# A change to a kernel

A Trainium2 kernel in Tile. Each change is traced through the code before it is run; then its result is given, and at the end why.

## The inputs

The reference program's inputs, by name, type and shape:

~~~text
L0_attn_hidden_states: float32 [8, 512, 256]
L0_attn_attention_mask: float32 [4, 256]
L0_attn_rel_embeddings: float32 [128, 256]
L0_attn_Wq: float32 [256, 256]
L0_attn_bq: float32 [256]
L0_attn_Wk: float32 [256, 256]
L0_attn_bk: float32 [256]
L0_attn_Wv: float32 [256, 256]
L0_attn_bv: float32 [256]
L0_attn_Wo: float32 [256, 256]
L0_attn_bo: float32 [256]
L0_attn_ln_scale: float32 [256]
L0_attn_ln_bias: float32 [256]
L0_ffn_W1: float32 [1024, 256]
L0_ffn_b1: float32 [1024]
L0_ffn_W2: float32 [256, 1024]
L0_ffn_b2: float32 [256]
L0_ffn_scale: float32 []
L1_attn_Wqkv: float32 [768, 256]
L1_attn_bqkv: float32 [768]
L1_attn_Wproj: float32 [256, 256]
L1_attn_bproj: float32 [256]
L1_ffn_router_weight: float32 [32, 256]
L1_ffn_router_bias: float32 [32]
L1_ffn_gate_w: float32 [32, 128, 256]
L1_ffn_up_w: float32 [32, 128, 256]
L1_ffn_down_w: float32 [32, 256, 128]
L1_ffn_shared_gate_w: float32 [256, 256]
L1_ffn_shared_up_w: float32 [256, 256]
L1_ffn_shared_down_w: float32 [256, 256]
~~~

## The kernel

This version passes the check below. Parts that the changes do not touch are left out, as marked.

~~~python
from collections import deque
from contextlib import ExitStack
from functools import partial
import numpy as np
import concourse.bass as bass
import concourse.tile as tile
from concourse import mybir
from concourse._compat import with_exitstack
from concourse.masks import make_identity
F32 = mybir.dt.float32
I32 = mybir.dt.int32
U32 = mybir.dt.uint32
AF = mybir.ActivationFunctionType
ALU = mybir.AluOpType
AX = mybir.AxisListType
PSUM = bass.MemoryType.PSUM
DRAM = bass.MemoryType.DRAM
P = 128
B, S, H = 8, 512, 256
NT = S // P
# ... lines 21 to 28 stand in the diff
NE = 32
TOPK = 4
ROUTE_SCALE = 2.5
LOW = -3.0e38
NTOK = B * S
NB = B * NT
NS = NTOK * TOPK // P + NE
ROW = 264
def _batch_norm_stats(nc, pool, tiles, eps, mhalf):
    n = len(tiles)
    mv = pool.tile([P, n, 2], F32, tag=f"mv{n}", name="mv")
    for i, t in enumerate(tiles):
        st = pool.tile([P, 6], F32, tag="bnst", name="st", bufs=4)
        nc.vector.bn_stats(st, t)
        nc.vector.bn_aggr(mv[:, i, :], st)
    var = pool.tile([P, n], F32, tag=f"var{n}", name="var")
    nc.vector.tensor_scalar(var, mv[:, :, 1], eps, None, ALU.add)
# ... lines 46 to 48 left out
def _normalize(nc, out, x, mv, rstd, i):
    nc.vector.tensor_scalar(out, x, mv[:, i, 0:1], rstd[:, i : i + 1], ALU.subtract, ALU.mult)
class _Evacuate:
    def __init__(self, nc, pattern="av"):
        self.nc, self.pattern, self.n = nc, pattern, 0
    def __call__(self, out, in_):
        on = self.pattern[self.n % len(self.pattern)]
        self.n += 1
        if on == "a":
            self.nc.scalar.copy(out, in_)
        else:
            self.nc.vector.tensor_copy(out, in_)
def _transpose_rows(nc, psum, evac, outT, tiles, ident):
    n = len(tiles)
    for k in range(NK):
        pt = psum.tile([P, S], F32, tag="misc", name="pt")
        for i, t in enumerate(tiles):
            nc.tensor.transpose(pt[:, i * P : (i + 1) * P], t[:, k * P : (k + 1) * P], ident)
        evac(outT[:, k, :], pt[:, : n * P])
def _l0_attention(nc, tc, a, x, ident, mhalf):
# ... lines 69 to 133 stand in the diff
                    _normalize(nc, xn[:, t, :], x[b][:, t, :], mv, rstd, t)
            def turn(k):
                pt = ps_m.tile([P, S], F32, tag="misc", name="pt")
# ... lines 137 to 155 stand in the diff
                    nc.tensor.matmul(
                        pv[:, :H], xnT[:, k, t * P : (t + 1) * P], wv[:, k, :], start=k == 0, stop=k == NK - 1
                    )
                nc.vector.tensor_tensor(
                    v[:, t, :, :HD],
                    pv[:, :H].rearrange("p (h d) -> p h d", d=HD),
# ... lines 162 to 277 stand in the diff
            def norm():
                mv, rstd = _batch_norm_stats(nc, sb, [xn[:, t, :] for t in range(NT)], 1e-7, mhalf)
                for t in range(NT):
                    _normalize(nc, xn[:, t, :], xn[:, t, :], mv, rstd, t)
                    nc.gpsimd.tensor_tensor(xn[:, t, :], xn[:, t, :], rows["ln_scale"], ALU.mult)
# ... lines 283 to 357 stand in the diff
        wp = pool("f_w", 1)
        sb = pool("f_sb", 2)
        ps_h = pool("f_psh", 3, space=PSUM)
        ps_o = pool("f_pso", 2, space=PSUM)
        ps_m = pool("f_psm", 3, space=PSUM)
        evac = _Evacuate(nc)
        w1 = wp.tile([P, NK, FF], F32, tag="w1", name="w1")
        w2 = wp.tile([P, NF, H], F32, tag="w2", name="w2")
        nc.sync.dma_start(w1, a["w1T"].rearrange("(k p) m -> p k m", p=P))
        nc.sync.dma_start(w2, a["w2T"].rearrange("(k p) m -> p k m", p=P))
        b1 = wp.tile([P, NF], F32, tag="b1", name="b1")
        nc.scalar.dma_start(b1, a["b1_col"])
        b2 = wp.tile([P, H], F32, tag="b2", name="b2")
        nc.scalar.dma_start(b2, a["b2"].partition_broadcast(P))
        scale = wp.tile([P, 1], F32, tag="scale", name="scale")
        nc.scalar.dma_start(scale, a["lora_scale"].partition_broadcast(P))
# ... lines 374 to 377 left out
        own = wp.tile([16, 4], F32, tag="own", name="own")
        nc.scalar.dma_start(own, a["own"])
        empty = wp.tile([P, ROW], F32, tag="empty", name="empty")
        nc.gpsimd.memset(empty, 0.0)
        fill = nc.sync.dma_start(
            rows.rearrange("(s p) c -> p s c", p=P), empty.unsqueeze(1).to_broadcast([P, NS, ROW])
# ... lines 384 to 386 left out
        with nc.allow_non_contiguous_dma(reason="a column of rows"):
            numbers = nc.sync.dma_start(
                rows.rearrange("(s p) c -> p s c", p=P)[:, :, H : H + 1].bitcast(I32), spare.unsqueeze(2)
            )
        few = []
        for n in range(2):
# ... lines 393 to 396 left out
            for t in tiles.values():
                nc.gpsimd.memset(t, 0.0)
            few.append(tiles)
        for b in range(B):
            ev1, ev2, gather1, gather2 = few[b % 2].values()
            mv, rstd = _batch_norm_stats(nc, sb, [x[b][:, t, :] for t in range(NT)], 1e-5, mhalf)
            xn = sb.tile([P, NT, H], F32, tag="xn", name="xn")
            for t in range(NT):
                _normalize(nc, xn[:, t, :], x[b][:, t, :], mv, rstd, t)
            xnT = sb.tile([P, NK, S], F32, tag="xnT", name="xnT")
            _transpose_rows(nc, ps_m, evac, xnT, [xn[:, t, :] for t in range(NT)], ident)
            pe1 = ps_m.tile([P, S], F32, tag="misc", name="pe1")
            nc.tensor.matmul(pe1[:4, :H], pick1, xn[:, 0, :], start=True, stop=True)
            nc.vector.scalar_tensor_tensor(
                ev1[:4],
                pe1[:4, :H].unsqueeze(1).to_broadcast([4, 4, H]),
                scale[:4],
                own[:4].unsqueeze(2).to_broadcast([4, 4, H]),
                ALU.mult,
                ALU.mult,
            )
            pe2 = ps_m.tile([P, S], F32, tag="misc", name="pe2")
            for r in range(4):
                nc.tensor.matmul(
                    pe2[:16, :64],
                    pick2[:, r, :],
                    xn[:, 0, :].rearrange("p (a r) -> p r a", r=4)[:, r, :],
# ... lines 424 to 426 left out
            nc.vector.scalar_tensor_tensor(
                ev2[:16],
                pe2[:16, :64].unsqueeze(1).to_broadcast([16, 4, 64]),
                scale[:16],
                own.unsqueeze(2).to_broadcast([16, 4, 64]),
                ALU.mult,
                ALU.mult,
# ... lines 434 to 436 left out
            nc.gpsimd.tensor_copy(odd2[:, :, 12:16], xnT[:, :, 10:17:2])
            pt = ps_m.tile([P, S], F32, tag="misc", name="ptl")
            for k in range(NK):
                nc.tensor.matmul(pt[:4, :], xnT[:, k, 2:9:2], xnT[:, k, :], start=k == 0, stop=k == NK - 1)
# ... lines 441 to 443 left out
            for f in range(NF):
                fs = slice(f * P, (f + 1) * P)
                ph = ps_h.tile([P, S], F32, tag="psh", name="ph")
                for k in range(NK):
                    nc.tensor.matmul(ph, w1[:, k, fs], xnT[:, k, :], start=k == 0, stop=False)
                nc.tensor.matmul(ph, ev1f[:, fs], gather1, start=False, stop=True)
                nc.scalar.activation(hT[:, f, :], ph, AF.Gelu, bias=b1[:, f : f + 1])
            pu = ps_m.tile([P, S], F32, tag="misc", name="pu")
# ... lines 452 to 461 left out
            for t in range(NT):
                ts = slice(t * P, (t + 1) * P)
                po = ps_o.tile([P, S], F32, tag="pso", name="po")
                for f in range(NF):
                    nc.tensor.matmul(po[:, :H], hT[:, f, ts], w2[:, f, :], start=f == 0, stop=False)
                nc.tensor.matmul(
                    po[:, :H], gather2[:, ts], ev2.rearrange("p i a -> p (i a)"), start=False, stop=True
                )
                nc.gpsimd.tensor_tensor(x[b][:, t, :], x[b][:, t, :], b2, ALU.add)
                nc.vector.tensor_tensor(x[b][:, t, :], x[b][:, t, :], po[:, :H], ALU.add)
        return fill, numbers
def _l1_attention(nc, tc, a, x, ident, mhalf):
    seen = [4] * 4 + [8] * 4
    with ExitStack() as ctx:
        pool = lambda name, bufs, **kw: ctx.enter_context(tc.tile_pool(name=name, bufs=bufs, **kw))
        wp = pool("b_w", 1)
        sb = pool("b_sb", 2)
        ps_q = pool("b_psq", 4, space=PSUM)
        ps_m = pool("b_psm", 3, space=PSUM)
        evac = _Evacuate(nc, "a")
# ... lines 482 to 487 left out
        nc.scalar.dma_start(bqkv, a["bqkv"].partition_broadcast(P))
        nc.scalar.dma_start(bproj, a["bproj"].partition_broadcast(P))
        def tokens(t):
            mv, rstd = _batch_norm_stats(nc, sb, [x[n][:, t, :] for n in range(B)], 1e-5, mhalf)
            qkv = sb.tile([P, B, 3 * H], F32, tag="qkv", name="qkv")
            for n in range(B):
                xl = sb.tile([P, H], F32, tag="xl", name="xl", bufs=3)
                _normalize(nc, xl, x[n][:, t, :], mv, rstd, n)
                xlT = sb.tile([P, NK, P], F32, tag="xlT", name="xlT", bufs=3)
                pt = ps_m.tile([P, S], F32, tag="misc", name="pt")
# ... lines 498 to 500 left out
                for c0, c1 in ((0, 2 * H), (2 * H, 3 * H)):
                    pq = ps_q.tile([P, S], F32, tag="psq", name="pq")
# ... lines 503 to 508 left out
        def mix(t, qkv):
            sc = sb.tile([P, B, 8, NH], F32, tag="sc", name="sc")
            for n in range(B):
                m = seen[n]
                prod = sb.tile([P, 8, H], F32, tag="prod", name="prod")
# ... lines 514 to 526 left out
            for n0, m in ((0, 4), (4, 8)):
# ... lines 528 to 534 left out
                total = sb.tile([P, 4, NH], F32, tag="total", name="total")
                nc.vector.tensor_reduce(total, s.rearrange("p n m h -> p n h m"), AX.X, ALU.add)
                rec = sb.tile([P, 4, NH], F32, tag="rec", name="rec")
# ... lines 538 to 540 left out
            for n in range(B):
                m = seen[n]
                prod = sb.tile([P, 8, H], F32, tag="prodv", name="prodv")
# ... lines 544 to 553 left out
                pt = ps_m.tile([P, S], F32, tag="misc", name="pt2")
# ... lines 555 to 557 left out
                pp = ps_m.tile([P, S], F32, tag="misc", name="pp")
# ... lines 559 to 568 left out
def _l1_ffn(nc, tc, a, x, out, ident, mhalf, rows, results, filled):
    with ExitStack() as ctx:
        pool = lambda name, bufs, **kw: ctx.enter_context(tc.tile_pool(name=name, bufs=bufs, **kw))
        wp = pool("m_w", 1)
        sb = pool("m_sb", 2)
        ps_g = pool("m_psg", 4, space=PSUM)
        ps_o = pool("m_pso", 2, space=PSUM)
        ps_m = pool("m_psm", 2, space=PSUM)
        evac = _Evacuate(nc)
# ... lines 578 to 583 left out
        rb, before = consts["router_bias"], consts["before"]
        dest = wp.tile([P, NB, TOPK], I32, tag="dest", name="dest")
        nc.sync.dma_start(dest, a["dest"])
        earlier = wp.tile([P, P], F32, tag="earlier", name="earlier")
        nc.sync.dma_start(earlier, a["earlier"])
        ones = wp.tile([P, P], F32, tag="ones", name="ones")
# ... lines 590 to 596 left out
        def route(b):
            mv, rstd = _batch_norm_stats(nc, sb, [x[b][:, t, :] for t in range(NT)], 1e-5, mhalf)
            xn = [payload[NT * b + t] for t in range(NT)]
# ... lines 600 to 604 left out
            pl = ps_m.tile([P, NT, NE], F32, tag="misc", name="pl")
# ... lines 606 to 610 left out
            scores = sb.tile([P, NT, NE], F32, tag="scores", name="scores")
# ... lines 612 to 623 left out
            same = sb.tile([P, NT, 4, 4], F32, tag="same", name="same")
# ... lines 625 to 657 left out
            total = sb.tile([P, NT], F32, tag="total", name="total")
# ... lines 659 to 664 left out
        for half in range(2):
# ... lines 666 to 673 left out
        def hidden(b, half):
            gate, up, _ = shared[half]
# ... lines 676 to 685 left out
        def add_shared(b, hids):
            for t in range(NT):
                po = ps_o.tile([P, S], F32, tag="pso", name="po")
# ... lines 689 to 701 left out
        def placed():
            n = wp.tile([P, NE], F32, tag="n", name="n")
            pn = ps_m.tile([P, S], F32, tag="misc", name="pn")
            nc.tensor.matmul(pn[:, :NE], ones, past[:, NB, :], start=True, stop=True)
            nc.vector.tensor_copy(n, pn[:, :NE])
            wide = wp.tile([P, NE, NE], F32, tag="wide", name="wide")
# ... lines 708 to 725 left out
            half = NB // 2
            for h in range(2):
                ts = slice(h * half, (h + 1) * half)
                pk = ps_m.tile([P, S], F32, tag="misc", name="pk")
# ... lines 730 to 741 left out
            slot = wp.tile([P, NB, TOPK], I32, tag="slot", name="slot")
            nc.vector.tensor_scalar(slot, top[:, :, :TOPK], 1.0, None, ALU.subtract)
            ws = wp.tile([P, TOPK, NB], F32, tag="ws", name="ws")
            for k in range(TOPK):
                eq = sb.tile([P, NB, NE], F32, tag="eq", name="eq")
                nc.vector.tensor_tensor(eq, key, top[:, :, k : k + 1].to_broadcast([P, NB, NE]), ALU.is_equal)
                nc.vector.tensor_tensor(eq, eq, wt, ALU.mult)
                nc.vector.tensor_reduce(ws[:, k, :], eq, AX.X, ALU.add)
            far = wp.tile([P, NS, NE], F32, tag="far", name="far")
            nc.vector.tensor_tensor(
                far,
                consts["tiles"].unsqueeze(2).to_broadcast([P, NS, NE]),
                behind.unsqueeze(1).to_broadcast([P, NS, NE]),
# ... lines 755 to 757 left out
            nc.vector.tensor_reduce(expert, far, AX.X, ALU.add)
# ... lines 759 to 761 left out
        slot, ws, expert = placed()
        scattered = {"rows": [], "results": []}
        def after(ins, others):
            info = mybir.DependencyInfo(mybir.DependencyClass.Sync, mybir.DependencyReason.DATA)
            for o in others:
                tc.add_manual_dep(ins.ins, o.ins.name, info, reason="rows of DRAM")
        def disjoint(ins, group):
# ... lines 769 to 772 left out
            scattered[group].append(ins)
        for k in range(TOPK):
            for t in range(NB):
# ... lines 776 to 778 left out
                disjoint(
                    nc.gpsimd.indirect_dma_start(
                        rows,
                        bass.IndirectOffsetOnAxis(ap=slot[:, t, k : k + 1].bitcast(U32), axis=0),
# ... lines 783 to 788 left out
        def fetch(s):
            w = sb.tile([P, 3 * H], F32, tag="w", name="w", bufs=6)
            e = nc.sync.value_load(expert[0:1, s : s + 1], min_val=0, max_val=NE - 1)
            nc.sync.dma_start(w, a["experts"][bass.ds(e, 1)].rearrange("e p c -> (e p) c"))
            r = sb.tile([P, ROW], F32, tag="r", name="r", bufs=8)
# ... lines 794 to 796 left out
        def spread(r):
            pt = ps_m.tile([P, S], F32, tag="misc", name="ptr")
            for k in range(NK):
                nc.tensor.transpose(pt[:, k * P : (k + 1) * P], r[:, k * P : (k + 1) * P], ident)
            rT = sb.tile([P, H], F32, tag="rT", name="rT", bufs=3)
            nc.vector.tensor_copy(rT, pt[:, :H])
            return rT
        def expert_hidden(w, rT):
# ... lines 805 to 814 left out
            act = sb.tile([P, P], F32, tag="acte", name="acte", bufs=3)
            nc.scalar.activation(act, pg[:, :P], AF.Silu)
            hid = sb.tile([P, P], F32, tag="hide", name="hide", bufs=3)
            nc.vector.tensor_tensor(hid, act, pg[:, P : 2 * P], ALU.mult)
            return hid
        def send(w, r, hid):
            po = ps_o.tile([P, S], F32, tag="pso", name="poe")
            nc.tensor.matmul(po[:, :H], hid, w[:, 2 * H :], start=True, stop=True)
            y = sb.tile([P, H], F32, tag="y", name="y", bufs=4)
            nc.scalar.activation(y, po[:, :H], AF.Copy, scale=r[:, H + 1 : H + 2])
            disjoint(
                nc.gpsimd.indirect_dma_start(
                    results,
                    bass.IndirectOffsetOnAxis(ap=r[:, H : H + 1].bitcast(U32), axis=0),
# ... lines 829 to 835 left out
        with tc.manual_schedule():
            tiles = {s: fetch(s) for s in range(AHEAD)}
            turned = {s: spread(tiles[s][1]) for s in range(2)}
            hid = expert_hidden(tiles[0][0], turned.pop(0))
            for s in range(NS):
                if s + AHEAD < NS:
                    tiles[s + AHEAD] = fetch(s + AHEAD)
                if s + 2 < NS:
                    turned[s + 2] = spread(tiles[s + 2][1])
                ahead = expert_hidden(tiles[s + 1][0], turned.pop(s + 1)) if s + 1 < NS else None
                send(*tiles.pop(s), hid)
                hid = ahead
        for b in range(B):
            for t in range(NT):
                i = NT * b + t
                z = sb.tile([P, TOPK, H], F32, tag="z", name="z", bufs=3)
# ... lines 852 to 856 left out
                nc.gpsimd.tensor_tensor(z[:, 3, :], z[:, 3, :], z[:, 2, :], ALU.add)
                for k in (0, 1, 3):
                    nc.vector.tensor_tensor(x[b][:, t, :], x[b][:, t, :], z[:, k, :], ALU.add)
            nc.sync.dma_start(out[b].rearrange("(t p) c -> p t c", p=P), x[b])
@with_exitstack
def decoder_kernel(ctx: ExitStack, tc: tile.TileContext, a: dict, out: bass.AP):
    nc = tc.nc
    keep = ctx.enter_context(tc.tile_pool(name="keep", bufs=1))
    x = []
    for b in range(B):
        t = keep.tile([P, NT, H], F32, tag=f"x{b}", name=f"x{b}")
        nc.sync.dma_start(t, a["x"][b].rearrange("(t p) c -> p t c", p=P))
        x.append(t)
    ident = keep.tile([P, P], F32, tag="ident", name="ident")
    make_identity(nc, ident)
    mhalf = keep.tile([P, 8], F32, tag="mhalf", name="mhalf")
    nc.gpsimd.memset(mhalf, -0.5)
    dram = ctx.enter_context(tc.tile_pool(name="sorted", bufs=1, space=DRAM))
    rows = dram.tile([NS * P, ROW], F32, tag="rows", name="rows")
    results = dram.tile([(NTOK * TOPK + NS * P), H], F32, tag="results", name="results")
    _l0_attention(nc, tc, a, x, ident, mhalf)
    filled = _l0_ffn(nc, tc, a, x, ident, mhalf, rows)
    _l1_attention(nc, tc, a, x, ident, mhalf)
    _l1_ffn(nc, tc, a, x, out, ident, mhalf, rows, results, filled)
def _buckets(r):
    d = np.abs(r)
    d = np.where(d < 32, 31, d)
# ... lines 884 to 900 stand in the diff
    pick2 = np.zeros((P, 4, 16), np.float32)
    for q in range(4):
        pick2[9 + 2 * i, q, 4 * q + i] = 1.0
    own = np.tile(np.eye(4, dtype=np.float32), (4, 1))
# ... lines 905 to 912 stand in the diff
        "before": before,
        "lower": np.tril(np.ones((NE, NE), np.float32), -1),
        "starts": (P * np.arange(NE)).astype(np.float32),
        "tiles": np.arange(NS).astype(np.float32),
        "earlier": np.triu(np.ones((P, P), np.float32), 1),
        "dest": (
            (P * np.arange(NB)[None, :, None] + m[:, None, None]) * TOPK + np.arange(TOPK)
        ).astype(np.int32),
        "spare": (NTOK * TOPK + P * np.arange(NS)[None, :] + m[:, None]).astype(np.int32),
    }
def _spread(w):
    out = np.zeros((*w.shape[:-1], NH, 32), w.dtype)
    out[..., :HD] = w.reshape(*w.shape[:-1], NH, HD)
    return out.reshape(*w.shape[:-1], NH * 32)
def _experts(gate, up, down):
    halves = lambda w: w.transpose(0, 2, 1).reshape(NE, NK, P, P).transpose(0, 2, 1, 3).reshape(NE, P, H)
    return np.concatenate([halves(gate), halves(up), down.transpose(0, 2, 1)], axis=2)
# ... lines 930 to 942 stand in the diff
        "ln_bias": v["L0_attn_ln_bias"],
        "relT": v["L0_attn_rel_embeddings"].T,
        "w1T": v["L0_ffn_W1"].T,
        "w2T": v["L0_ffn_W2"].T,
        "b1_col": v["L0_ffn_b1"].reshape(NF, P).T,
        "b2": v["L0_ffn_b2"],
        "lora_scale": v["L0_ffn_scale"].reshape(1),
        "wqkvT": v["L1_attn_Wqkv"].T,
        "wprojT": v["L1_attn_Wproj"].T,
        "bqkv": v["L1_attn_bqkv"],
        "bproj": v["L1_attn_bproj"],
        "routerT": v["L1_ffn_router_weight"].T,
        "router_bias": v["L1_ffn_router_bias"],
        "experts": _experts(v["L1_ffn_gate_w"], v["L1_ffn_up_w"], v["L1_ffn_down_w"]),
        "sgateT": v["L1_ffn_shared_gate_w"].T,
        "supT": v["L1_ffn_shared_up_w"].T,
        "sdownT": v["L1_ffn_shared_down_w"].T,
        **_constants(),
    }
def kernel(**inputs):
# ... lines 963 to 966 left out
    for name, v in _layout({k: np.asarray(v) for k, v in inputs.items()}).items():
        v = np.ascontiguousarray(v)
        arrays[f"in_{name}"] = v
        args[name] = nc.dram_tensor(f"in_{name}", v.shape, mybir.dt.from_np(v.dtype), kind="ExternalInput").ap()
    out = nc.dram_tensor("out", (B, S, H), F32, kind="ExternalOutput").ap()
# ... lines 972 to 975 left out
~~~

## The check

Each version is built for the chip and then run in the instruction-level simulator with its race detector on. The run must end, and the outputs must be finite and agree with the reference within bounds. A version can fail by a data race, a semaphore race, a deadlock, NaN or inf, wrong values, a read of memory that it has not written, or a refusal by the build. The simulator fills memory that was never written with NaN and refuses most reads of bytes that still belong to an earlier tile. Tile gives a tile its slot at its first write; tiles of one tag take their slots in the order in which the code first writes them, while other ready work may be reordered; a deadlock over slots is found when the kernel is built. The race detector takes semaphore waits and drains, with what follows from them, as order. Queue order serves between TensorE's matmuls and transposes, except in the row-tile case below; on another engine it does not order a compute instruction's write after an earlier compute instruction's read, whatever the distance. It also counts as data races, when nothing orders them, two engines on one PSUM bank and 32-partition quadrant, reads included; two matmuls from different row tiles of one tiling mode into one bank and quadrant; and two Pool instructions in which different Q7 cores both read or both write the same 16 partitions, the cores being counted from each operand's start partition. A wait on an engine's compute instruction covers its earlier compute instructions. Most reads of SBUF or PSUM bytes last written under another tensor's name are refused, padding included.

## Change 1, to the kernel above

~~~diff
--- before.py
+++ after.py
@@ -21,8 +21,9 @@
 NK = H // P
 NH, HD = 16, 16
 NG = 4
-W = 512
+W = 256
 WIN = 3 * P
+NSHIFT = 4
 SCALE = 1.0 / float(np.sqrt(np.float32(48.0)))
 FF = 1024
 NF = FF // P
@@ -69,65 +70,125 @@
     with ExitStack() as ctx:
         pool = lambda name, bufs, **kw: ctx.enter_context(tc.tile_pool(name=name, bufs=bufs, **kw))
         wp = pool("a_w", 1)
-        dram = pool("a_dram", 6, space=DRAM)
+        dram = pool("a_dram", 1, space=DRAM)
         ps_a = pool("a_psa", 2, space=PSUM)
         ps_s = pool("a_pss", 3, space=PSUM)
         ps_t = pool("a_pst", 1, space=PSUM)
-        ps_m = pool("a_psm", 2, space=PSUM)
+        ps_c = pool("a_psc", 1, space=PSUM)
+        ps_m = pool("a_psm", 1, space=PSUM)
         evac = _Evacuate(nc)
-        wq = wp.tile([P, NK, H], F32, tag="wq", name="wq")
-        wk = wp.tile([P, NK, H], F32, tag="wk", name="wk")
+        wq = wp.tile([P, NK, NH, 32], F32, tag="wq", name="wq")
+        wk = wp.tile([P, NK, NH, 32], F32, tag="wk", name="wk")
         wv = wp.tile([P, NK, H], F32, tag="wv", name="wv")
         wo = wp.tile([P, NG, H], F32, tag="wo", name="wo")
-        nc.sync.dma_start(wk, a["wk"].rearrange("(k p) m -> p k m", p=P))
-        nc.sync.dma_start(wq, a["wq"].rearrange("(k p) m -> p k m", p=P))
+        nc.sync.dma_start(wk.rearrange("p k h e -> p k (h e)"), a["wk_pad"].rearrange("(k p) m -> p k m", p=P))
+        nc.sync.dma_start(wq.rearrange("p k h e -> p k (h e)"), a["wq_pad"].rearrange("(k p) m -> p k m", p=P))
         nc.scalar.dma_start(wv, a["wv"].rearrange("(k p) m -> p k m", p=P))
         nc.scalar.dma_start(wo, a["wo_pad"].rearrange("(g p) m -> p g m", p=P))
-        bq = wp.tile([P, NK], F32, tag="bq", name="bq")
-        bk = wp.tile([P, NK], F32, tag="bk", name="bk")
-        nc.scalar.dma_start(bq, a["bq_col"])
-        nc.scalar.dma_start(bk, a["bk_col"])
         rows = {}
         for name in ("bv", "bo", "ln_scale", "ln_bias"):
             rows[name] = wp.tile([P, H], F32, tag=name, name=name)
             nc.scalar.dma_start(rows[name], a[name].partition_broadcast(P))
-        heads = wp.tile([P, P // HD], F32, tag="heads", name="heads")
-        nc.scalar.dma_start(heads, a["head_rows"])
-        sums = wp.tile([P, P], F32, tag="sums", name="sums")
-        nc.scalar.dma_start(sums, a["sum_rows"])
-        posc = wp.tile([P, NK, W], F32, tag="posc", name="posc")
-        posp = wp.tile([P, NK, W], F32, tag="posp", name="posp")
+        aside = wp.tile([P, 2, P], F32, tag="aside", name="aside")
+        nc.scalar.dma_start(aside[:, 0, :], a["later"])
+        nc.scalar.dma_start(aside[:, 1, :], a["earlier"])
+        posc = wp.tile([P, NG, W], F32, tag="posc", name="posc")
+        posp = wp.tile([P, NG, W], F32, tag="posp", name="posp")
+        bias = wp.tile([P, 4, NG], F32, tag="bias", name="bias")
+        shift = [dram.tile([4 * P, 2 * W], F32, tag=f"shift{n}", name=f"shift{n}") for n in range(NSHIFT)]
         with tc.tile_pool(name="a_pos", bufs=1) as pp:
+            zeros = pp.tile([P, 2 * W], F32, tag="zeros", name="zeros")
+            nc.gpsimd.memset(zeros, 0.0)
+            for d in shift:
+                nc.sync.dma_start(
+                    d.rearrange("(q p) w -> p q w", p=P), zeros.unsqueeze(1).to_broadcast([P, 4, 2 * W])
+                )
             relT = pp.tile([P, NK, P], F32, tag="relT", name="relT")
             nc.sync.dma_start(relT, a["relT"].rearrange("(k p) m -> p k m", p=P))
-            bk_row = pp.tile([P, H], F32, tag="bk_row", name="bk_row")
-            nc.sync.dma_start(bk_row, a["bk"].partition_broadcast(P))
             oh = pp.tile([P, 2, W], F32, tag="oh", name="oh")
             nc.sync.dma_start(oh, a["onehot"].rearrange("t p w -> p t w"))
-            pk_ps = ps_m.tile([P, W], F32, tag="misc", name="pk_ps")
-            for k in range(NK):
-                nc.tensor.matmul(pk_ps[:, :H], relT[:, k, :], wk[:, k, :], start=k == 0, stop=k == NK - 1)
-            pk = pp.tile([P, H], F32, tag="pk", name="pk")
-            nc.vector.tensor_tensor(pk, pk_ps[:, :H], bk_row, ALU.add)
-            for g in range(NK):
+            tail = pp.tile([P, 2], F32, tag="tail", name="tail")
+            nc.sync.dma_start(tail, a["tail"])
+            b_rows = {}
+            for name in ("bq", "bk"):
+                b_rows[name] = pp.tile([P, NH, 32], F32, tag=name, name=name)
+                nc.sync.dma_start(b_rows[name].rearrange("p h e -> p (h e)"), a[name + "_pad"].partition_broadcast(P))
+            def position_keys(lhsT, out):
+                ps = ps_m.tile([P, S], F32, tag="misc", name="pk_ps")
+                keys = ps[:, :H].rearrange("p (h d) -> p h d", d=HD)
+                for k in range(NK):
+                    nc.tensor.matmul(keys, lhsT(k), wk[:, k, :, :HD], start=k == 0, stop=k == NK - 1)
+                nc.vector.tensor_tensor(
+                    out, keys, b_rows["bk"][:, :, :HD], ALU.add
+                )
+            pk = pp.tile([P, NH, 32], F32, tag="pk", name="pk")
+            nc.vector.memset(pk, 0.0)
+            position_keys(lambda k: relT[:, k, :], pk[:, :, :HD])
+            ends = []
+            for n, c in enumerate((P - 1, 0)):
+                f = pp.tile([P, NH, HD], F32, tag=f"end{n}", name=f"end{n}")
+                position_keys(lambda k: relT[:, k, c : c + 1].to_broadcast([P, P]), f)
+                ends.append(f)
+            for g in range(NG):
                 for t, dst in ((0, posc), (1, posp)):
-                    pe = ps_a.tile([P, W], F32, tag="psa", name="pe")
-                    nc.tensor.matmul(pe, pk[:, g * P : (g + 1) * P], oh[:, t, :], start=True, stop=True)
+                    pe = ps_a.tile([P, S], F32, tag="psa", name="pe")
+                    nc.tensor.matmul(
+                        pe[:, :W], pk[:, 4 * g : 4 * g + 4, :].rearrange("p h e -> p (h e)"), oh[:, t, :], start=True, stop=True
+                    )
                     if t == 0:
-                        nc.vector.tensor_copy(dst[:, g, :], pe)
+                        nc.vector.tensor_copy(dst[:, g, :], pe[:, :W])
                     else:
-                        nc.scalar.mul(dst[:, g, :], pe, SCALE)
+                        nc.scalar.mul(dst[:, g, :], pe[:, :W], -SCALE)
+                    nc.vector.tensor_copy(dst[:, g, W - 1 : W], tail[:, t : t + 1])
+            for (w, name), e0 in (((wq, "bq"), HD), ((wk, "bk"), HD + 2)):
+                for n, f in enumerate(ends):
+                    e = e0 + n
+                    for k in range(NK):
+                        prod = pp.tile([P, NH, HD], F32, tag="prod", name="prod")
+                        nc.vector.tensor_tensor(prod, w[:, k, :, :HD], f, ALU.mult)
+                        nc.vector.tensor_reduce(w[:, k, :, e : e + 1].rearrange("p h e -> p (h e)"), prod, AX.X, ALU.add)
+                    prod = pp.tile([P, NH, HD], F32, tag="prod", name="prod")
+                    nc.vector.tensor_tensor(prod, b_rows[name][:, :, :HD], f, ALU.mult)
+                    nc.vector.tensor_reduce(b_rows[name][:, :, e : e + 1].rearrange("p h e -> p (h e)"), prod, AX.X, ALU.add)
+            pb = ps_m.tile([P, S], F32, tag="misc", name="pb")
+            for n, (name, e) in enumerate((("bq", HD + 2), ("bq", HD + 3), ("bk", HD), ("bk", HD + 1))):
+                row = pp.tile([P, NH, 32], F32, tag=f"row{n}", name=f"row{n}")
+                nc.vector.tensor_copy(row, b_rows[name])
+                nc.vector.memset(row[:, :, e : e + 1], 1.0)
+                for g in range(NG):
+                    c = NG * n + g
+                    nc.tensor.matmul(
+                        pb[:, c : c + 1],
+                        row[:, 4 * g : 4 * g + 4, :].rearrange("p h e -> p (h e)"),
+                        ident[:, 0:1],
+                        start=True,
+                        stop=True,
+                    )
+            flat = bias.rearrange("p n g -> p (n g)")
+            nc.vector.tensor_scalar(flat[:, : 2 * NG], pb[:, : 2 * NG], -SCALE, None, ALU.mult)
+            nc.vector.tensor_copy(flat[:, 2 * NG :], pb[:, 2 * NG : 4 * NG])
         sb = pool("a_sb", 2)
         vpads = []
         for n in range(2):
             v = wp.tile([P, NT, NH, 32], F32, tag=f"v{n}", name=f"v{n}")
             nc.gpsimd.memset(v, 0.0)
-            nc.gpsimd.memset(v[:, :, :, HD : HD + 1], 1.0)
             vpads.append(v)
-        def project(b):
+        winc = []
+        for n in range(2):
+            for i in range(NT):
+                w = wp.tile([P, 2, S], F32, tag=f"winc{n}{i}", name=f"winc{n}{i}")
+                nc.gpsimd.memset(w, 0.0)
+                winc.append(w)
+        ctx_ps = ps_c.tile([P, S], F32, tag="ctx", name="ctx_ps")
+        def near(i):
+            lo, hi = max(0, i - 1), min(NT, i + 2)
+            return lo, hi, (lo - i + 1) * P, (hi - i + 1) * P
+        states, sm = {}, {}
+        def begin(b):
             xn = sb.tile([P, NT, H], F32, tag="xn", name="xn")
             xnT = sb.tile([P, NK, S], F32, tag="xnT", name="xnT", bufs=1)
-            qT, kT, v = [], [], vpads[b % 2]
+            v = vpads[b % 2]
+            states[b] = xn, xnT, v
             def norm():
                 mv, rstd = _batch_norm_stats(nc, sb, [x[b][:, t, :] for t in range(NT)], 1e-5, mhalf)
                 for t in range(NT):
@@ -137,19 +198,6 @@
                 for t in range(NT):
                     nc.tensor.transpose(pt[:, t * P : (t + 1) * P], xn[:, t, k * P : (k + 1) * P], ident)
                 evac(xnT[:, k, :], pt)
-            def half(g, w, out):
-                pq = ps_m.tile([P, S], F32, tag="misc", name="pq")
-                for k in range(NK):
-                    nc.tensor.matmul(
-                        pq, w[:, k, g * P : (g + 1) * P], xnT[:, k, :], start=k == 0, stop=k == NK - 1
-                    )
-                if w is wq:
-                    t = sb.tile([P, S], F32, tag="qT", name="qT", bufs=4)
-                    nc.vector.tensor_scalar(t, pq, bq[:, g : g + 1], SCALE, ALU.add, ALU.mult)
-                else:
-                    t = sb.tile([P, S], F32, tag="kT", name="kT", bufs=4)
-                    nc.scalar.activation(t, pq, AF.Identity, bias=bk[:, g : g + 1])
-                out.append(t)
             def values(t):
                 pv = ps_m.tile([P, S], F32, tag="misc", name="pv")
                 for k in range(NK):
@@ -162,116 +210,157 @@
                     rows["bv"].rearrange("p (h d) -> p h d", d=HD),
                     ALU.add,
                 )
-            steps = [norm] + [partial(turn, k) for k in range(NK)]
-            for g in range(NK):
-                steps += [partial(half, g, wq, qT), partial(half, g, wk, kT)]
-            steps += [partial(values, t) for t in range(NT)]
-            return steps, (xn, qT, kT, v)
-        def near(i):
-            lo, hi = max(0, i - 1), min(NT, i + 2)
-            return lo, hi, (lo - i + 1) * P, (hi - i + 1) * P
-        def positions(state, hp):
-            _, qT, kT, _ = state
-            g = 2 * hp // 8
-            shifted = ([], [])
-            own = ([], [])
+            return [norm] + [partial(turn, k) for k in range(NK)], [partial(values, t) for t in range(NT)]
+        def project(b, g):
+            xnT = states[b][1]
+            sm[b, g] = out = [sb.tile([P, S], F32, tag=f"sm{n}", name=f"sm{n}") for n in range(4)]
+            def half(w, n, scale):
+                pq = ps_m.tile([P, S], F32, tag="misc", name="pq")
+                for k in range(NK):
+                    nc.tensor.matmul(
+                        pq,
+                        w[:, k, 4 * g : 4 * g + 4, :].rearrange("p h e -> p (h e)"),
+                        xnT[:, k, :],
+                        start=k == 0,
+                        stop=k == NK - 1,
+                    )
+                nc.scalar.activation(out[n], pq, AF.Identity, bias=bias[:, n, g : g + 1], scale=scale)
+                nc.vector.tensor_scalar(out[n + 1], pq, scale, bias[:, n + 1, g : g + 1], ALU.mult, ALU.add)
+            return [partial(half, wq, 0, -SCALE), partial(half, wk, 2, 1.0)]
+        def heads(hp):
+            r = 2 * (hp % 2)
+            return [slice(32 * (r + j), 32 * (r + j) + 32) for j in range(2)]
+        def strips(n, i, pas):
+            b, hp = units[n]
+            st = sb.tile([P, 4, W], F32, tag="strip", name="strip", bufs=3)
             for j in range(2):
-                row = heads[:, (2 * hp + j) % 8 : (2 * hp + j) % 8 + 1]
-                for t, src in enumerate((qT[g], kT[g])):
-                    m = sb.tile([P, S], F32, tag=f"own{t}", name="own", bufs=5)
-                    nc.vector.tensor_scalar(m, src, row, None, ALU.mult)
-                    own[t].append(m)
-            def strip(i, t, pos):
+                nc.scalar.copy(st[:, 2 * j : 2 * j + 2, :].rearrange("p t w -> p (t w)"), pas[j])
+            own = sb.tile([P, 2, 2, P], F32, tag="own", name="own", bufs=2)
+            nc.gpsimd.tensor_tensor(
+                own,
+                aside.unsqueeze(2).to_broadcast([P, 2, 2, P]),
+                st[:, :, W - 1 : W].rearrange("p (j t) o -> p t j o", t=2).to_broadcast([P, 2, 2, P]),
+                ALU.mult,
+            )
+            d = shift[(NT * n + i) % NSHIFT]
+            nc.sync.dma_start(
+                bass.AP(d.tensor, d.offset + P + 1, [[2 * W, P], [2 * W * P, 4], [1, W - 1]]), st[:, :, : W - 1]
+            )
+            wc = winc[NT * (n % 2) + i]
+            wk_ = sb.tile([P, 2, WIN], F32, tag="winp", name="winp", bufs=7)
+            def read():
                 lo, hi, c0, c1 = near(i)
-                st = sb.tile([P, 2, W], F32, tag="strip", name="strip", bufs=3)
-                for j in range(2):
-                    pa = ps_a.tile([P, W], F32, tag="psa", name="pa")
-                    nc.tensor.matmul(
-                        pa, own[t][j][:, i * P : (i + 1) * P], pos[:, g, :], start=True, stop=True
-                    )
-                    evac(st[:, j, :], pa)
-                d = dram.tile([2, P, W], F32, tag="shift", name="shift")
-                nc.sync.dma_start(d.rearrange("j p w -> p j w"), st)
-                win = sb.tile([P, 2, WIN], F32, tag=f"win{t}", name="win", bufs=8)
-                shifted[t].append(win)
-                reads.append(
-                    lambda: nc.sync.dma_start(
-                        win[:, :, c0:c1],
+                for t, dst in ((0, wc[:, :, lo * P : hi * P]), (1, wk_[:, :, c0:c1])):
+                    nc.sync.dma_start(
+                        dst,
                         bass.AP(
                             d.tensor,
-                            d.offset + P - 1 + c0,
-                            [[W - 1, P], [P * W, 2], [1, c1 - c0]],
+                            d.offset + t * 2 * W * P + P + c0,
+                            [[2 * W - 1, P], [4 * W * P, 2], [1, c1 - c0]],
                         ),
                     )
-                )
-                if len(reads) > 1:
-                    reads.pop(0)()
-            steps = [
-                partial(strip, i, t, pos) for i in range(NT) for t, pos in enumerate((posc, posp))
-            ]
-            return steps, (shifted, own)
-        def scores(hp, placed, i, j):
-            shifted, own = placed
-            g = 2 * hp // 8
-            q, k = own[0][j], own[1][j]
+                for t, dst in ((0, wc[:, :, i * P : (i + 1) * P]), (1, wk_[:, :, P : 2 * P])):
+                    nc.gpsimd.tensor_tensor(dst, dst, own[:, t], ALU.add)
+            reads.append(read)
+            wins[n, i] = wc, wk_
+        def products(n, i):
+            b, hp = units[n]
+            s = sm[b, hp // 2]
+            scs = [ps_s.tile([P, S], F32, tag="pss", name="sc") for j in range(2)]
+            cut = i * P
+            for n0, c0, c1 in ((0, 0, cut), (1, cut, S)):
+                if c0 == c1:
+                    continue
+                for sc, rs in zip(scs, heads(hp)):
+                    nc.tensor.matmul(
+                        sc[:, c0:c1], s[n0][rs, cut : cut + P], s[2 + n0][rs, c0:c1], start=c0 == 0, stop=False,
+                        skip_group_check=True,
+                    )
+            if n + 1 < len(units):
+                first_strips(n + 1, i)
+            return scs
+        def first_strips(n, i):
+            b, hp = units[n]
+            s = sm[b, hp // 2]
+            pas = [ps_a.tile([P, S], F32, tag="psa", name="pa") for j in range(2)]
+            for t, (src, pos) in enumerate(((s[0], posc), (s[2], posp))):
+                for pa, rs in zip(pas, heads(hp)):
+                    nc.tensor.matmul(
+                        pa[:, t * W : (t + 1) * W], src[rs, i * P : (i + 1) * P], pos[rs, hp // 2, :], start=True, stop=True,
+                    )
+            strips(n, i, pas)
+        def near_keys(n, i, j, sc):
             lo, hi, c0, c1 = near(i)
-            qs = slice(i * P, (i + 1) * P)
-            sc = ps_s.tile([P, S], F32, tag="pss", name="sc")
-            nc.tensor.matmul(sc, q[:, qs], k, start=True, stop=False)
-            for cols, jc, jp in (
-                (slice(0, lo * P), 0, slice(W - P, W)),
-                (slice(hi * P, S), W - 1, slice(0, P)),
-            ):
-                n = cols.stop - cols.start
-                if n:
-                    nc.tensor.matmul(
-                        sc[:, cols],
-                        q[:, qs],
-                        posc[:, g, jc : jc + 1].to_broadcast([P, n]),
-                        start=False,
-                        stop=False,
-                    )
-                    nc.tensor.matmul(sc[:, cols], posp[:, g, jp], k[:, cols], start=False, stop=False)
             for m in range(lo, hi):
                 nc.tensor.matmul(
                     sc[:, m * P : (m + 1) * P],
-                    shifted[1][m][:, j, (i - m + 1) * P : (i - m + 2) * P],
+                    wins[n, m][1][:, j, (i - m + 1) * P : (i - m + 2) * P],
                     ident,
                     start=False,
                     stop=m == hi - 1,
-                )
-            nc.vector.tensor_tensor(
-                sc[:, lo * P : hi * P], sc[:, lo * P : hi * P], shifted[0][i][:, j, c0:c1], ALU.add
-            )
-            nmax = sb.tile([P, 1], F32, tag="nmax", name="nmax", bufs=4)
-            nc.vector.tensor_reduce(nmax, sc, AX.X, ALU.max, negate=True)
-            e = sb.tile([P, S], F32, tag="e", name="e", bufs=3)
-            nc.scalar.activation(e, sc, AF.Exp, bias=nmax)
+                    is_transpose=True,
+                    skip_group_check=True,
+                )
+        def weights(n, i, j, sc):
+            b, hp = units[n]
+            e = sb.tile([P, S], F32, tag="e", name="e", bufs=4)
+            low = sb.tile([P, 1], F32, tag="low", name="low", bufs=6)
+            nc.vector.tensor_tensor_reduce(e, sc, wins[n, i][0][:, j, :], 1.0, -LOW, ALU.add, ALU.min, low)
+            r = 2 * (hp % 2) + j
+            nc.scalar.activation(e, e, AF.Exp, bias=low, scale=-1.0, accum_out=totals[b, hp // 2][:, i, r : r + 1])
             return e
-        def transposed(e):
+        def turned(e):
             et_ps = ps_t.tile([P, S], F32, tag="pst", name="et_ps")
             for m in range(NT):
                 ms = slice(m * P, (m + 1) * P)
                 nc.tensor.transpose(et_ps[:, ms], e[:, ms], ident)
-            et = sb.tile([P, S], F32, tag="et", name="et")
-            evac(et, et_ps)
+            et = sb.tile([P, S], F32, tag="et", name="et", bufs=4)
+            nc.vector.tensor_copy(et, et_ps)
             return et
-        def weigh(v, h, i, et, ctx_ps):
-            rs = slice(32 * (h % 4), 32 * (h % 4) + 32)
+        def weigh(n, i, ets):
+            b, hp = units[n]
+            v = states[b][2]
             for m in range(NT):
-                nc.tensor.matmul(
-                    ctx_ps[rs, i * P : (i + 1) * P],
-                    v[:, m, h, :],
-                    et[:, m * P : (m + 1) * P],
-                    start=m == 0,
-                    stop=m == NT - 1,
-                )
-        def finish(b, xn, cns):
+                for j, rs in enumerate(heads(hp)):
+                    nc.tensor.matmul(
+                        ctx_ps[rs, i * P : (i + 1) * P],
+                        v[:, m, 2 * hp + j, :],
+                        ets[j][:, m * P : (m + 1) * P],
+                        start=m == 0,
+                        stop=m == NT - 1,
+                        skip_group_check=True,
+                    )
+            if i < NT - 1:
+                return
+            g = hp // 2
+            if hp % 2 == 0:
+                contexts[b, g] = sb.tile([P, S], F32, tag="c", name="c", bufs=2)
+            half = slice(64 * (hp % 2), 64 * (hp % 2) + 64)
+            nc.scalar.copy(contexts[b, g][half], ctx_ps[half])
+            if hp % 2:
+                side.append(partial(divide, b, g))
+                if g == NG - 1:
+                    side.extend(finish(b))
+        def divide(b, g):
+            rec = sb.tile([P, NT, 4], F32, tag="rec", name="rec")
+            nc.vector.reciprocal(rec, totals.pop((b, g)))
+            wide = sb.tile([P, NT, P], F32, tag="wide", name="wide", bufs=1)
+            nc.gpsimd.tensor_copy(
+                wide.rearrange("p i (r e) -> p i r e", e=32), rec.unsqueeze(3).to_broadcast([P, NT, 4, 32])
+            )
+            spread = ps_m.tile([P, S], F32, tag="misc", name="spread")
+            for i in range(NT):
+                nc.tensor.transpose(spread[:, i * P : (i + 1) * P], wide[:, i, :], ident)
+            cn = sb.tile([P, S], F32, tag="cn", name="cn", bufs=5)
+            nc.vector.tensor_tensor(cn, contexts.pop((b, g)), spread, ALU.mult)
+            cns[b].append(cn)
+        def finish(b):
+            xn = states[b][0]
             def out(t):
                 po = ps_m.tile([P, S], F32, tag="misc", name="po")
                 for g in range(NG):
                     nc.tensor.matmul(
-                        po[:, :H], cns[g][:, t * P : (t + 1) * P], wo[:, g, :], start=g == 0, stop=g == NG - 1
+                        po[:, :H], cns[b][g][:, t * P : (t + 1) * P], wo[:, g, :], start=g == 0, stop=g == NG - 1
                     )
                 nc.vector.tensor_tensor(xn[:, t, :], xn[:, t, :], po[:, :H], ALU.add)
                 nc.gpsimd.tensor_tensor(xn[:, t, :], xn[:, t, :], rows["bo"], ALU.add)
@@ -283,75 +372,65 @@
                     nc.gpsimd.tensor_tensor(xn[:, t, :], xn[:, t, :], rows["ln_bias"], ALU.add)
                     nc.gpsimd.tensor_tensor(x[b][:, t, :], x[b][:, t, :], xn[:, t, :], ALU.add)
             return [partial(out, t) for t in range(NT)] + [norm]
-        def context(ctx_ps):
-            c = sb.tile([P, S], F32, tag="c", name="c", bufs=1)
-            nc.scalar.copy(c, ctx_ps)
-            def divide(done):
-                total = ps_m.tile([P, S], F32, tag="misc", name="total")
-                nc.tensor.matmul(total, sums, c, start=True, stop=True)
-                rec = sb.tile([P, S], F32, tag="rec", name="rec", bufs=1)
-                nc.vector.reciprocal(rec, total)
-                cn = sb.tile([P, S], F32, tag="cn", name="cn", bufs=5)
-                nc.vector.tensor_tensor(cn, c, rec, ALU.mult)
-                done.append(cn)
-            return divide
-        reads = []
-        side = deque()
         units = [(b, hp) for b in range(B) for hp in range(NH // 2)]
-        blocks = [(i, j) for i in range(NT) for j in range(2)]
-        states = {}
-        todo, states[0] = project(0)
-        for step in todo:
-            step()
-        strips, placed = positions(states[0], 0)
-        for step in strips:
-            step()
+        reads, urgent, side, wins, totals, contexts = [], deque(), deque(), {}, {}, {}
         cns = {b: [] for b in range(B)}
-        waiting = deque()
-        def weigh_next():
-            n, i, j, et = waiting.popleft()
-            b, hp = units[n]
-            if (hp % 2, i, j) == (0, 0, 0):
-                open_ctx.append(ps_m.tile([P, S], F32, tag="misc", name="ctx_ps"))
-            weigh(states[b][3], 2 * hp + j, i, et, open_ctx[-1])
-            if (hp % 2, i, j) == (1, NT - 1, 1):
-                side.append(partial(context(open_ctx.pop()), cns[b]))
-                if hp == NH // 2 - 1:
-                    side.extend(finish(b, states[b][0], cns[b]))
-        open_ctx, es = [], deque()
-        for n, (b, hp) in enumerate(units):
-            if hp == NH // 2 - 4 and b + 1 < B:
-                todo, states[b + 1] = project(b + 1)
-                side.extend(todo)
-            strips, upcoming = [], None
-            if n + 1 < len(units):
-                nb, nhp = units[n + 1]
-                if nb != b:
-                    while side:
-                        side.popleft()()
-                strips, upcoming = positions(states[nb], nhp)
-            for m, (i, j) in enumerate(blocks):
-                es.append((n, i, j, scores(hp, placed, i, j)))
-                if m < len(strips):
-                    strips[m]()
-                elif reads:
-                    reads.pop(0)()
-                if side:
-                    side.popleft()()
-                if len(es) > 2:
-                    un, ui, uj, e = es.popleft()
-                    waiting.append((un, ui, uj, transposed(e)))
-                if len(waiting) > 1:
-                    weigh_next()
-            placed = upcoming
-        while es:
-            un, ui, uj, e = es.popleft()
-            waiting.append((un, ui, uj, transposed(e)))
-            weigh_next()
-        while waiting:
-            weigh_next()
-        while side:
-            side.popleft()()
+        with tc.manual_schedule():
+            turns, vals = begin(0)
+            for f in turns + project(0, 0) + vals:
+                f()
+            for i in range(NT):
+                first_strips(0, i)
+            while reads:
+                reads.pop(0)()
+            es, ets = None, deque()
+            def drain(now):
+                nonlocal es
+                done = es and [turned(es[1][0])]
+                new = None
+                if now:
+                    n, i, scs = now
+                    new = []
+                    for j in range(2):
+                        near_keys(n, i, j, scs[j])
+                        new.append(weights(n, i, j, scs[j]))
+                    new = (n, i), new
+                if done:
+                    ets.append((es[0], done + [turned(es[1][1])]))
+                es = new
+            for n, (b, hp) in enumerate(units):
+                if hp % 2 == 0:
+                    totals[b, hp // 2] = sb.tile([P, NT, 4], F32, tag="totals", name="totals", bufs=3)
+                    if hp in (0, NH // 2 - 2):
+                        while side:
+                            side.popleft()()
+                    if hp // 2 + 1 < NG:
+                        urgent.extend(project(b, hp // 2 + 1))
+                    elif b + 1 < B:
+                        urgent.extend(project(b + 1, 0))
+                        side.extend(vals)
+                    if hp // 2 == NG - 2 and b + 1 < B:
+                        turns, vals = begin(b + 1)
+                        side.extend(turns)
+                else:
+                    while urgent:
+                        urgent.popleft()()
+                for i in range(NT):
+                    scs = products(n, i)
+                    if len(reads) > 1 or n + 1 == len(units) and reads:
+                        reads.pop(0)()
+                    drain((n, i, scs))
+                    if len(ets) > 1:
+                        weigh(*ets[0][0], ets[0][1])
+                        ets.popleft()
+                    if urgent or side:
+                        (urgent or side).popleft()()
+            drain(None)
+            while ets:
+                weigh(*ets[0][0], ets[0][1])
+                ets.popleft()
+            while side:
+                side.popleft()()
 def _l0_ffn(nc, tc, a, x, ident, mhalf, rows):
     with ExitStack() as ctx:
         pool = lambda name, bufs, **kw: ctx.enter_context(tc.tile_pool(name=name, bufs=bufs, **kw))
@@ -884,17 +963,15 @@
     far = np.ceil(np.log(d / 32) / np.log(127 / 32) * 31 - 1e-6) + 32
     return np.where(d <= 32, d, far * np.sign(r)).astype(np.int64)
 def _constants():
-    j = np.arange(W)
-    r = 255 - j
     onehot = np.zeros((2, P, W), np.float32)
-    onehot[0, np.clip(_buckets(r) + 64, 0, 127), j] = 1.0
-    r = j - 255
-    onehot[1, np.clip(64 - _buckets(-r), 0, 127), j] = 1.0
-    head_rows = np.zeros((P, P // HD), np.float32)
-    head_rows[np.arange(P), np.arange(P) // HD] = 1.0
-    sum_rows = np.zeros((P, P), np.float32)
+    j = np.arange(W - 1)
+    for t, r in enumerate((127 - j, j - 127)):
+        onehot[t, np.clip(_buckets(r) + 64, 0, 127), j] += 1.0
+        onehot[t, np.where(r > 0, 127, 0), j] -= 1.0
     m = np.arange(P)
-    sum_rows[m // 32 * 32 + HD, m] = 1.0
+    tail = np.zeros((P, 2), np.float32)
+    for e, t, value in ((HD, 0, 1.0), (HD + 1, 0, -1.0), (HD + 2, 1, -SCALE), (HD + 3, 1, SCALE)):
+        tail[m % 32 == e, t] = value
     i = np.arange(4)
     pick1 = np.zeros((P, 4), np.float32)
     pick1[1 + 2 * i, i] = 1.0
@@ -905,8 +982,8 @@
     before = (i[None, :] < i[:, None]).astype(np.float32).reshape(16)
     return {
         "onehot": onehot,
-        "head_rows": head_rows,
-        "sum_rows": sum_rows,
+        "tail": tail,
+        "later": np.tril(np.ones((P, P), np.float32), -1),
         "pick1": pick1,
         "pick2": pick2,
         "own": own,
@@ -930,13 +1007,12 @@
 def _layout(v):
     return {
         "x": v["L0_attn_hidden_states"],
-        "wq": v["L0_attn_Wq"],
-        "wk": v["L0_attn_Wk"],
+        "wq_pad": _spread(v["L0_attn_Wq"]),
+        "wk_pad": _spread(v["L0_attn_Wk"]),
         "wv": v["L0_attn_Wv"],
         "wo_pad": _spread(v["L0_attn_Wo"].T).T,
-        "bq_col": v["L0_attn_bq"].reshape(NK, P).T,
-        "bk_col": v["L0_attn_bk"].reshape(NK, P).T,
-        "bk": v["L0_attn_bk"],
+        "bq_pad": _spread(v["L0_attn_bq"]),
+        "bk_pad": _spread(v["L0_attn_bk"]),
         "bv": v["L0_attn_bv"],
         "bo": v["L0_attn_bo"],
         "ln_scale": v["L0_attn_ln_scale"],
~~~

### Trace

1. The diff, hunk by hunk.
   - Constants: `W` 512 to 256, `NSHIFT = 4`.
   - Attention setup: PSUM pools 2+3+1+1+1. `wq`/`wk` become [P, NK, NH, 32]. New `aside`, `bias`, four DRAM tiles `shift{n}` of [512, 512], a zero fill, `tail`, `ends`, extra weight columns, `pb`, `winc`, and one `ctx_ps`.
   - `begin`/`project`: `half` now writes tags `sm0`..`sm3`; values become a separate list.
   - `heads`, `strips`, `products`, `first_strips`, `near_keys`, `weights`, `turned`, `weigh`, `divide`: tags `strip` (3), `own` (2), `winp` (7), `e` (4), `low` (6), `et` (4), `c` (2), `cn` (5).
   - Driver: everything under `tc.manual_schedule()`, with `reads`, `urgent` and `side`.
   - Host: `onehot`, `tail`, `later`, padded weights and biases.

2. PSUM space. 2+3+1+1+1 = 8 tiles of one 2 KiB bank each, and 8 banks exist per partition. It fits exactly.

3. Do row tiles collide? `s[n0][rs, ...]` uses 32 rows, and the two heads of a pair use different row groups. Head 0 writes only `scs[0]` and head 1 only `scs[1]`; `pas` is split likewise. One bank therefore sees one row tile in that mode, and the slot passes to another head only after VectorE or ScalarE has read it. In `weigh`, the heads write different quadrants of `ctx_ps`. `start` at m==0 clears the bits of a finished block only, and the Trainium skill's page on PSUM says that data is left in place. This closes.

4. DRAM skew. The write begins at column P+1 and covers 255 columns, 129 to 383, of a 512-wide row. The read has row step 2W-1, so row p reads columns 128+c0-p to 127+c1-p. The extremes are 1 and 511, inside the row. Unwritten columns hold the zero fill. Plane 2j+t matches `t * 2 * W * P` and `4 * W * P`. This closes on bounds.

5. Fold of the far positions. `q` carries dims 16 and 17 as products with the two ends, and a 1 in 18 or 19 through `bias`; `k` carries the mirror. Variant 0 serves key columns below `cut`, and variant 1 the rest. Inside the diagonal block, `own` adds the difference of the ends with `later` for the query strip and `earlier` for the key strip. The `tail` signs agree. In `weights` the sign is negated throughout, the minimum goes to `low`, and exp(-e + low) is the usual softmax numerator.

6. Host `onehot` for t = 1. Formerly `64 - _buckets(-r)`, now `_buckets(r) + 64`. Is `_buckets` odd? For |r| < 32, d becomes 31 and `np.where(d <= 32, d, ...)` returns 31 for either sign. The old index there is 33 and the new one is 95. At |r| = 32 they are 32 and 96; beyond that they agree. The position term for near keys therefore changes. How far the outputs move depends on the size of the relative embeddings, which the printed lines do not show. It stands as a possible wrong value, met only if a run happens.

7. Slot lifetimes in the steady loop. `products(n, i)` calls `first_strips(n + 1, i)`, which writes `own` and appends `read`. The driver then pops a read when `len(reads) > 1`.
   - n=0, i=0: own 4 written, one read pending, no pop.
   - i=1: own 5 written, two pending, read 4 popped; its Pool adds consume own 4.
   - i=2: own 6 needs the slot of own 4, whose readers were just issued.
   - Crossing into n=1, i=0: own 8 is written after read 6 was popped at i=3; read 7 is popped next.
   Two slots suffice here, without a spare.

8. Other tags. `winp` number K reuses the slot of K-7. At unit n, step i, the popped read writes window (n+1, i-1) and reuses window (n-1, i), whose last use was `near_keys(n-1, i+1)` or earlier. `sm` has two generations: `project(b, g+1)` runs in unit 2g, after the last products of group g-1. For `c`, the third tile is written in unit 5, step 1; `divide(0, 0)` ran in unit 2, step 2. `cn` has five, and the FIFO order puts `out` before the next batch's second `divide`. `xnT` has one slot: `project(0, 3)` runs in unit 4, steps 0 and 1, and the first `turn` in step 3. These close.

9. The prologue, by hand. Before the loop:
   `for i in range(NT): first_strips(0, i)`
   then `while reads: reads.pop(0)()`.
   Each `strips` call executes `own = sb.tile(..., bufs=2)` and `nc.gpsimd.tensor_tensor(own, ...)`. The readers of `own` are `nc.gpsimd.tensor_tensor(dst, dst, own[:, t], ALU.add)`, which sit inside `read()`, and `reads.append(read)` only stores it.
   - i=0: own 0 takes slot 0; read 0 stored.
   - i=1: own 1 takes slot 1; read 1 stored.
   - i=2: own 2 needs slot 0. Own 0 is released only after its adds in read 0, which the code issues after i=3.
   - i=3: own 3 needs slot 1, held until read 1.
   Does a line pop a read between? No; the pop loop stands after the `for`.

10. Could another order free the slot? The loop stands inside `with tc.manual_schedule():`, so the order taken is the written one. Both the writer of own 2 and the adds of read 0 are on Pool, in that written order. In that order a blocked third write holds the adds behind it. Own 2 waits on read 0, and read 0 stands behind own 2. `strip` with three slots is not caught alike: its DMA and its `own` reader are issued in the same call, so strip 3 can reuse strip 0.

11. Weighing. The `own` cycle arises in the prologue, on the third trip, whatever the data, and is found when the kernel is built. The changed near buckets of step 6 are a second fault whose visibility is uncertain, and no output exists until the first is passed. The remaining doubt is whether the manual schedule would let the stored reads move ahead of the third write; the printed lines point to written order. The forecast is a slot deadlock on `own`.

Verdict before the run: it deadlocks (chance of passing: 6 in 100).

### Result

The version deadlocked.

~~~text
DeadlockException: Deadlock detected!
Tile own_392 (needed by I-393, InstTensorTensor from kernel.py::239) is waiting for a slot of tag 'own' (without tag= or offset=, a tile's tag is its name) of pool 'a_sb' (bufs=2); all of that tag's slots are held by own_366, own_379.
If the tiles on a line above must be live at the same time, raise bufs= for their tag or give some of them another tag.
  line 1048, in kernel: with tile.TileContext(nc) as tc:
~~~

## Trying a fix

Steps 9 and 10 found it: own_392 is own 2, refused at Pool's I-393 because own_366 and own_379, owns 0 and 1, hold both slots. The prologue needs the loop's interleaving of reads; popping there restores it without widening the tag.

~~~diff
--- before.py
+++ after.py
@@ -382,4 +382,6 @@
             for i in range(NT):
                 first_strips(0, i)
+                if len(reads) > 1:
+                    reads.pop(0)()
             while reads:
                 reads.pop(0)()
~~~

Read 0 is now issued after own 1 and read 1 after own 2, so each third write finds its slot releasable. At most two reads stay stored, the window order is unchanged, and no SBUF is added. The remaining risk is the bucket change of step 6: index 95 in place of 33 for near distances could show as wrong values. Other hidden faults in so wide a change also lower the chance. Chance of passing: 62 in 100.

The patched version gave wrong values.

~~~text
output 0 (8, 512, 256): relative error 2.052e-01 (under 2e-2 is asked for); farthest at (0, 241, 202): 36.32120132446289 for -11.001693725585938
~~~

### A second try, on top of the first

The first deadlock is gone: the run reaches its output, and a fault that it hid now shows as relative error 2.052e-01 against 2e-2. The message names one output element, not its source. Step 6 names the line: `onehot[t, np.clip(_buckets(r) + 64, 0, 127), j] += 1.0` serves both strips, but the key strip used `64 - _buckets(-r)`. `_buckets` returns the unsigned `d` up to 32, so it is not odd there. At all 65 distances with |r| at most 32, the key strip takes position 95 or 96 instead of 33 or 32. Recounting the fold, skew and tail signs gives no other difference. The key strip must get its old index back. Making `_buckets` odd would also alter the query strip, whose index already agrees.

~~~diff
--- before.py
+++ after.py
@@ -969,5 +969,6 @@
     j = np.arange(W - 1)
     for t, r in enumerate((127 - j, j - 127)):
-        onehot[t, np.clip(_buckets(r) + 64, 0, 127), j] += 1.0
+        index = 64 - _buckets(-r) if t else 64 + _buckets(r)
+        onehot[t, np.clip(index, 0, 127), j] += 1.0
         onehot[t, np.where(r > 0, 127, 0), j] -= 1.0
     m = np.arange(P)
~~~

The key strip again selects 33 at |r| below 32 and 32 at |r| = 32, as in the passing kernel; farther distances keep their index. The subtracted ends stay as they are, since they depend only on the sign of r. Only host constants change, so slots and order do not move. The remaining risk is a second numeric fault, such as the fp32 transposes in `near_keys` not adding to the products. Chance of passing: 82 in 100.

The patched version passed the check.

The run of the first try confirms the popped prologue: the deadlock went. The run of the second confirms the restored index, the only change between the two runs, although no chip ran the patched version. The patch cures both faults. It gives up issuing all four prologue strips ahead of the reads: Pool now meets the adds of read 0 before the third `own` write. More `bufs` for `own` is another place, not tried here, at a cost in SBUF.

## Why change 1 failed

The rule for slots comes from the message: a tile waits while all its tag's slots are held. In the starting kernel, `strip` itself popped a read once two were stored, and those reads used no `own` tile.

The second rule is arithmetic: `64 - _buckets(-r)` equals `64 + _buckets(r)` only where `_buckets` is odd. The starting kernel kept a separate line for each strip, which protected it.

On a chip. The build stops while the instructions are being ordered, so no program exists and nothing reaches a chip.

The trace in hindsight. Steps 9 and 10 decided the deadlock, and they hold. Step 10 took written order under `tc.manual_schedule()` from the printed lines, and the message fits it.

Step 6 left open how far the outputs move. The runs settle it: with the deadlock cured and the new index kept, the outputs left the bounds, and with the old index restored they were within them.

The patched version keeps `bufs=2`, which bears out step 7: the steady loop needs no third slot.

To carry over. When a change defers the readers of a tile into stored closures, count at each write of that tag the tiles whose readers are still stored, the new one included, in the prologue separately from the steady loop, against that tag's `bufs`. When it merges two formulas that differ by a sign, test the function for oddness at small arguments too.
